# A change to a kernel

A Trainium2 kernel in raw Bass. Each change is traced through the code before it is run; then its result is given, and at the end why.

## The inputs

From the reference program:

~~~python
kernel_name = 'mk_adaln_ffn_d1_seqx_r4_a46738'
_drawn_inputs = setup_inputs
def setup_inputs(seed: int=0):
    np.random.seed(seed)
    _w = jnp.asarray
    def _rec_inputs():
        import jax
        import jax.numpy as jnp
        _rk = jax.random.key(seed)
        x = -7.109e-05 + 0.9999 * jax.random.normal(jax.random.fold_in(_rk, 1), (32, 64, 512), jnp.float32)
        _lenS = 64 - jax.random.randint(jax.random.fold_in(_rk, 7), (32,), 0, max(1, 64 // 4) + 1, jnp.int32)
        _lenS2 = 64 - jax.random.randint(jax.random.fold_in(_rk, 8), (32,), 0, max(1, 64 // 4) + 1, jnp.int32)
        itok_B_1_198 = jax.random.randint(jax.random.fold_in(_rk, 11), (32,), 1, 199, jnp.int32)
        return (x, itok_B_1_198)
    x, itok_B_1_198 = _rec_inputs()
    def _L0_cond_setup():
        import jax, jax.numpy as jnp
        import numpy as np
        B, C, T = (128, 64, 512)
        S, D = (200, 64)
        key = jax.random.key(seed)
        k1, k2, k3 = jax.random.split(key, 3)
        x = jax.random.normal(k1, (B, C, T), dtype=jnp.float32)
        conditions = jax.random.randint(k2, (B,), 0, S, dtype=jnp.int64)
        weights = jax.random.normal(k3, (S, C, D), dtype=jnp.float32) / jnp.sqrt(jnp.float32(C))
        return {'x': x, 'conditions': conditions, 'weights': weights}
    _L0_cond_all = _L0_cond_setup()
    _L0_cond_in = {k: v for k, v in _L0_cond_all.items() if k in ('weights',)}
    del _L0_cond_all
    def _L0_ffn_setup():
        import jax, jax.numpy as jnp
        import numpy as np
        B, S, D = (4, 512, 512)
        E, F, K = (8, 256, 2)
        SF = 256
        EPS = 1e-06
        def _rmsnorm(x, w, eps=EPS):
            var = jnp.mean(x * x, axis=-1, keepdims=True)
            return x * jax.lax.rsqrt(var + eps) * w
        key = jax.random.key(seed)
        ks = jax.random.split(key, 9)
        g = lambda k, shape, scale: jax.random.normal(k, shape, jnp.float32) * scale
        return {'x': g(ks[0], (B, S, D), 1.0), 'rms_weight': jnp.ones((D,), jnp.float32), 'router_w': g(ks[1], (D, E), 0.02), 'w_gate': g(ks[2], (E, D, F), 0.02), 'w_up': g(ks[3], (E, D, F), 0.02), 'w_down': g(ks[4], (E, F, D), 0.02), 'sw_gate': g(ks[5], (D, SF), 0.02), 'sw_up': g(ks[6], (D, SF), 0.02), 'sw_down': g(ks[7], (SF, D), 0.02)}
    _L0_ffn_all = _L0_ffn_setup()
    _L0_ffn_in = {k: v for k, v in _L0_ffn_all.items() if k in ('rms_weight', 'router_w', 'w_gate', 'w_up', 'w_down', 'sw_gate', 'sw_up', 'sw_down')}
    del _L0_ffn_all
    return {'x': x, 'itok_B_1_198': itok_B_1_198, 'L0_cond_weights': _L0_cond_in['weights'], 'L0_ffn_rms_weight': _L0_ffn_in['rms_weight'], 'L0_ffn_router_w': _L0_ffn_in['router_w'], 'L0_ffn_w_gate': _L0_ffn_in['w_gate'], 'L0_ffn_w_up': _L0_ffn_in['w_up'], 'L0_ffn_w_down': _L0_ffn_in['w_down'], 'L0_ffn_sw_gate': _L0_ffn_in['sw_gate'], 'L0_ffn_sw_up': _L0_ffn_in['sw_up'], 'L0_ffn_sw_down': _L0_ffn_in['sw_down']}
def setup_inputs(seed=0):
    import zlib
    import numpy as np
    out = dict(_drawn_inputs(seed))
    spreads = {'L0_ffn_rms_weight': (1.0, 0.6)}
    factors = {}
    for name, (base, spread) in spreads.items():
        noise = np.random.default_rng([zlib.crc32(name.encode()), seed]).standard_normal(out[name].shape)
        drawn = base * np.exp(spread * noise) if base else spread * noise
        out[name] = jnp.asarray(drawn.astype(out[name].dtype))
    for name, factor in factors.items():
        out[name] = (out[name] * factor).astype(out[name].dtype)
    return out
~~~

## The kernel

This version passes the check below. Parts that the changes do not touch are left out, as marked.

~~~python
from contextlib import ExitStack
import concourse.bass as bass
from concourse import mybir
from concourse.bass import IndirectOffsetOnAxis
ALU = mybir.AluOpType
ACT = mybir.ActivationFunctionType
F32 = mybir.dt.float32
F16 = mybir.dt.float16
I32 = mybir.dt.int32
U32 = mybir.dt.uint32
AX = mybir.AxisListType
P = 128
EPS = 1e-6
H_SHIFT = 11
W_SHIFT = 14
A_SHIFT = 14
EXPONENT = 0x7F800000
RSQRT_SEED = 0x5F3759DF
TINY = 1e-30
HUGE = 1e36
PARTS = ((0, 0), (0, 1), (1, 0))
def adaln_moe_kernel(nc, x, cond, cond_w, rms_w, router_w, w_gate, w_up, w_down, s_gate, s_up, s_down, out):
    B, C, D = x.shape
    S = cond_w.shape[0]
    E, F = w_gate.shape[0], w_gate.shape[2]
    TOP = 2
    NE = E + 1
    NT = B * C // P
    PB = P // C
    ST = 3
    NP = NT // 2
    DC, FC = D // P, F // P
    GU, DN = DC * 2 * F, FC * D
    WE = GU + DN
    NR = TOP * NT + E - 1
    SA = NT // 2
    R0, R1 = SA, SA + NR
    N = NT + NR
    UNROLLED = R0 + 2
    COMBINE_LAG = 4
    assert SA == NP and E == NP and (R1 - 1 - UNROLLED) % 2 == 0
    x_rows = x.rearrange("b c t -> (b c) t")
    out_rows = out.rearrange("b c t -> (b c) t")
    cond_rows = cond_w.rearrange("s c d -> (s c) d")
    h_rows = nc.dram_tensor("h_rows", (NT * P, D), F32).ap()
    odd_T = nc.dram_tensor("odd_T", (NP * P, 2 * D), F16).ap()
    y_routed = nc.dram_tensor("y_routed", (NR * P, D), F32).ap()
    base = nc.dram_tensor("base", (NP * P, D), F32).ap()
    with ExitStack() as ctx:
        def sb(name, shape, dt=F32):
            return ctx.enter_context(nc.sbuf_tensor(name, shape, dt))
        def psum(name):
            return ctx.enter_context(nc.psum_tensor(name, [P, D], F32))
        def sem(name):
            return ctx.enter_context(nc.semaphore(name))
        W_all = sb("W", [P, NE * 2 * WE + NP // 2 * D * 2], F16)
        W = W_all[:, 0:NE * 2 * WE].rearrange("p (e l w) -> p e l w", e=NE, l=2)
        Wf = W_all[:, :].bitcast(F32)
        x_odd = Wf[:, (NE - 2) * WE:(NE - 2) * WE + NP * D].rearrange("p (i d) -> p i d", d=D)
        x_even = Wf[:, (NE - 2) * WE + NP * D:(NE - 2) * WE + NT * D].rearrange("p (i d) -> p i d", d=D)
        y_mine = Wf[:, WE:WE + TOP * NT * D].rearrange("p (n k d) -> p n k d", n=NT, k=TOP)
        y_last = Wf[:, WE + TOP * NT * D:WE + (TOP * NT + NP) * D].rearrange("p (j d) -> p j d", d=D)
        stage = sb("stage", [P, ST, WE])
        h = sb("h", [P, 4, D])
        one_hot_row = h[:, :, :].rearrange("p s d -> p (s d)").bitcast(F16).rearrange("p (m s) -> p m s", s=P)
        sums_early = stage[:, 0:2, :].rearrange("p s w -> p (s w)").rearrange("p (j k d) -> p j k d", k=2, d=D)
        sums_late = h[:, :, :].rearrange("p (j k) d -> p j k d", k=2)
        JE = 2 * WE // (2 * D)
        oddT = sb("oddT", [P, 2, D], F16)
        rows = sb("rows", [P, 2, D])
        rowsT = sb("rowsT", [P, 2, 2, D], F16)
        a = sb("a", [P, 2, F])
        a_scaled = sb("a_scaled", [P, 2, F])
        silu = sb("silu", [P, 2, F])
        aT = sb("aT", [P, 2, 2, F], F16)
        y = sb("y", [P, 2, D])
        cw = sb("cw", [P, NT, C])
# ... lines 78 to 114 left out
        top = sb("top", [P, TOP, NT])
        tsum = sb("tsum", [P, NT])
        sel = sb("sel", [P, NT, E], F16)
        before = sb("before", [P, P], F16)
# ... lines 119 to 147 left out
        pG = [psum("pG0"), psum("pG1")]
        pY = [psum("pY0"), psum("pY1")]
        pH = [psum("pH0"), psum("pH1")]
        pT = [psum("pT0"), psum("pT1")]
        pC = [pG[1], pY[1], pT[0], pT[1]]
        pLogits = pH[0][:, 0:2 * E]
        pRank = pY[1][:, 0:NT * E]
        pCount = pY[1][:, NT * E:NT * E + E]
        pRows = pY[1][:, 0:NR]
        small_loaded = sem("small_loaded")
        x_loaded = [sem(f"x_loaded{g}") for g in range(3)]
# ... lines 159 to 182 left out
        wscale_ready = sem("wscale_ready")
        gu_hi_ready = sem("gu_hi_ready")
        dn_hi_ready = sem("dn_hi_ready")
        gu_lo_ready = sem("gu_lo_ready")
        dn_scaled = sem("dn_scaled")
        dn_lo_ready = sem("dn_lo_ready")
        exp_in = sem("exp_in")
        exp_out = sem("exp_out")
        sel_ready = sem("sel_ready")
        rank_ready = sem("rank_ready")
        rank_taken = sem("rank_taken")
        places_ready = sem("places_ready")
        steps_marked = sem("steps_marked")
        step_hots_ready = sem("step_hots_ready")
        row_hots_ready = sem("row_hots_ready")
        inverse_ready = sem("inverse_ready")
        rows_table = sem("rows_table")
        step_tables = sem("step_tables")
        rows_loaded = [sem("rows_loaded0"), sem("rows_loaded1")]
        gathered = [sem("gathered0"), sem("gathered1")]
        rowsT_ready = sem("rowsT_ready")
        rhi_ready = sem("rhi_ready")
        rlo_ready = sem("rlo_ready")
        gu_ready = sem("gu_ready")
        silu_ready = sem("silu_ready")
        a_ready = sem("a_ready")
        row_scales = sem("row_scales")
        as_ready = sem("as_ready")
        aT_ready = sem("aT_ready")
        ahi_ready = sem("ahi_ready")
        alo_ready = sem("alo_ready")
        down_ready = sem("down_ready")
        y_ready = sem("y_ready")
        y_stored = [sem("y_stored0"), sem("y_stored1")]
        sums_loaded = sem("sums_loaded")
        y_gathered = [sem(f"y_gathered{n}") for n in range(NT)]
        c_part = sem("c_part")
        c_done = sem("c_done")
        out_written = sem("out_written")
        block = ctx.enter_context(nc.Block())
        def stored(eng, t):
            eng.wait_ge(y_stored[t % 2], 16 * (t // 2 + 1))
        def tile_of(n):
            return n + 1 - 2 * (n % 2)
        def over_rows(ap, width):
            return ap.rearrange("p (m o) -> p m o", o=1).to_broadcast([P, ap.shape[-1], width])
        def over_choices(ap, width):
            return ap.rearrange("p (o s) -> p o s", o=1).to_broadcast([P, TOP * NT, width])
        def gu_chunk(part, c):
            return part.rearrange("p (m c f) -> p c m f", m=2, c=DC)[:, c]
        @block.sync
        def _(sp):
            sp.dma_start(cond_i[:, :], cond.rearrange("(a b) -> a b", a=1).to_broadcast([P, B])).then_inc(small_loaded, 16)
            sp.dma_start(rms[:, :], rms_w.rearrange("(p c) -> p c", c=DC)).then_inc(small_loaded, 16)
            sp.dma_start(router_raw[:, :, :], router_w.rearrange("(p c) e -> p c e", c=DC)).then_inc(small_loaded, 16)
            x_pairs = x_rows.rearrange("(j k p) t -> p j k t", k=2, p=P)
            out_pairs = out_rows.rearrange("(j k p) t -> p j k t", k=2, p=P)
            base_tiles = base.rearrange("(j p) t -> p j t", p=P)
            def load_x(g, lo, hi):
                sp.dma_start(x_even[:, lo:hi, :], x_pairs[:, lo:hi, 0, :]).then_inc(x_loaded[g], 16)
                sp.dma_start(x_odd[:, lo:hi, :], x_pairs[:, lo:hi, 1, :]).then_inc(x_loaded[g], 16)
            def load_expert(n, gate, up, down):
                s = n % ST
                sp.dma_start(stage[:, s, 0:DC * F], gate.rearrange("(p c) f -> p (c f)", c=DC)).then_inc(stage_loaded[s], 16)
                sp.dma_start(stage[:, s, DC * F:GU], up.rearrange("(p c) f -> p (c f)", c=DC)).then_inc(stage_loaded[s], 16)
                sp.dma_start(stage[:, s, GU:WE], down.rearrange("(p c) d -> p (c d)", c=FC)).then_inc(stage_loaded[s], 16)
# ... lines 249 to 255 left out
            def store_h(b, m, f):
                s = 2 * (m % 2)
                sp.wait_ge(h_ready, 2 * b + 2)
                if f:
                    sp.wait_ge(h_stored, 16 * b)
                sp.dma_start(h_rows[bass.ds(b * 2 * P, 2 * P), :].rearrange("(i p) t -> p i t", p=P),
                             h[:, s:s + 2, :]).then_inc(h_stored, 16)
            def next_weights(b):
                sp.wait_ge(gu_lo_ready, b + 1)
                sp.wait_ge(dn_lo_ready, b + 1)
                e = b + ST - 1
                load_expert(b + ST, w_gate[e], w_up[e], w_down[e])
            def store_y(t, k):
                sp.wait_ge(y_ready, t + 1)
                dst = base[t * P:(t + 1) * P, :] if isinstance(t, int) and t < R0 else y_routed[bass.ds((t - R0) * P, P), :]
                sp.dma_start(dst, y[:, k, :]).then_inc(y_stored[k], 16)
            for b in range(NP):
                store_h(b, b % 2, b)
                if b >= 3:
                    store_y(b - 3, (b - 3) % 2)
                sp.wait_ge(odd_lo_ready, b + 1)
                sp.dma_start(odd_T[b * P:(b + 1) * P, :], oddT[:, :, :].rearrange("p l d -> p (l d)")).then_inc(odd_stored, 16)
                if b + ST < NE:
                    next_weights(b)
            for t in range(NP - 3, NP):
                store_y(t, t % 2)
            def load_rows(t):
                sp.wait_ge(gu_ready, t - 1)
                sp.dma_start(rowsT[:, t % 2, :, :].rearrange("p l d -> p (l d)"),
                             odd_T[(t - R1) * P:(t - R1 + 1) * P, :]).then_inc(rows_loaded[t % 2], 16)
            sp.wait_ge(gu_lo_ready, NE)
            sp.wait_ge(dn_lo_ready, NE)
            sp.wait_ge(inverse_ready, 1)
            stored(sp, NP - 2)
            stored(sp, NP - 1)
            with sp.Fori(0, JE) as j:
                store_y(2 * j + R0, 0)
                sp.dma_start(sums_early[:, bass.ds(j, 1), 0, :], x_pairs[:, bass.ds(j, 1), 1, :]).then_inc(sums_loaded, 16)
                store_y(2 * j + (R0 + 1), 1)
                sp.dma_start(sums_early[:, bass.ds(j, 1), 1, :], base_tiles[:, bass.ds(j, 1), :]).then_inc(sums_loaded, 16)
            for j in range(JE, NP):
                store_y(2 * j + R0, 0)
                sp.dma_start(sums_late[:, j - JE, 0, :], x_pairs[:, j, 1, :]).then_inc(sums_loaded, 16)
                store_y(2 * j + R0 + 1, 1)
                sp.dma_start(sums_late[:, j - JE, 1, :], base_tiles[:, j, :]).then_inc(sums_loaded, 16)
            with sp.Fori(R0 // 2 + NP, (R1 - 5) // 2) as g:
                for k in range(2):
                    store_y(2 * g + k, k)
            sp.wait_ge(odd_stored, 16 * NP)
            for t in range(R1 - 5, N - 3):
                if t < R1:
                    store_y(t, t % 2)
                if t + 3 >= R1:
                    load_rows(t + 3)
            def store_out(n):
                sp.wait_ge(c_done, n + 1)
                j, k = n // 2, n % 2
                src = sums_early[:, j, k, :] if j < JE else sums_late[:, j - JE, k, :]
                sp.dma_start(out_pairs[:, j, 1 - k, :], src).then_inc(out_written, 16)
            for n in range(NT):
                store_out(n)
            sp.wait_ge(out_written, 16 * NT)
        @block.gpsimd
        def _(pool):
            g_ = nc.gpsimd
            small = dict(allow_small_or_imprecise_dtypes=True)
            g_.memset(ident[:, :], 0.0).then_inc(pool_done, 1)
            g_.memset(before[:, :], 1.0).then_inc(pool_done, 1)
            g_.memset(bd[:, :, :], 0.0).then_inc(pool_done, 1)
            for b in range(PB):
                pool.wait_ge(pool_done, 3 + b)
                g_.iota(row_in_c[b * C:(b + 1) * C, :], [[0, 1]], base=0, channel_multiplier=1, **small).then_inc(pool_done, 1)
            pool.wait_ge(small_loaded, 48)
            pool.wait_ge(pool_done, 3 + PB)
            g_.tensor_scalar(cond_f[:, :], cond_i[:, :], 0.0, S - 1.0, ALU.max, ALU.min).then_inc(pool_done, 1)
            pool.wait_ge(pool_done, 4 + PB)
            for b in range(PB):
                if b:
                    pool.wait_ge(idx_ready, b)
                part = slice(b * C, (b + 1) * C)
                mine = cond_f[part, :].rearrange("p (i b) -> p b i", b=PB)[:, b, :]
                g_.tensor_scalar(cond_idx[part, :], mine, float(C), row_in_c[part, 0:1],
                                 ALU.mult, ALU.add).then_inc(idx_ready, 1)
            pool.wait_ge(idx_ready, PB)
            def gather_cond(g):
                for i in range(2 * g, 2 * g + 2):
                    g_.indirect_dma_start(out=cw[:, i, :], out_offset=None, in_=cond_rows,
                                          in_offset=IndirectOffsetOnAxis(ap=cond_idx[:, i:i + 1], axis=0)
                                          ).then_inc(cw_loaded[g], 16)
# ... lines 345 to 350 left out
            def reduce_max(n, k):
                pool.wait_ge(wmax_ready, n + 1)
                pool.wait_ge(dmax_ready, n + 1)
                g_.partition_all_reduce(gmx[:, k, :], mx[:, k, :], P, bass.bass_isa.ReduceOp.max).then_inc(wgmax_ready, 1)
            def down_low(n, k, f):
                e = n
                pool.wait_ge(wscale_ready, n + 1)
                g_.tensor_scalar(down_scaled[:, :], stage[:, n % ST, GU:WE], scl[:, k, 1:2], None, ALU.mult).then_inc(dn_scaled, 1)
                pool.wait_ge(dn_hi_ready, n + 1)
                pool.wait_ge(dn_scaled, n + 1)
                g_.tensor_tensor(W[:, e, 1, GU:WE], down_scaled[:, :], W[:, e, 0, GU:WE], ALU.subtract).then_inc(dn_lo_ready, 1)
            pool.wait_ge(small_reduced, 1)
            g_.partition_all_reduce(small_gmax[:, :], small_max[:, :], P, bass.bass_isa.ReduceOp.max).then_inc(small_ready, 1)
            reduce_max(0, 0)
            g_.affine_select(out=before[:, :], in_=before[:, :], compare_op=ALU.is_gt, fill=0.0,
                             base=0, pattern=[[1, P]], channel_multiplier=-1).then_inc(const_ready, 1)
            g_.memset(ones[:, :], 1.0).then_inc(const_ready, 1)
            g_.iota(iota_row[:, :], [[1, P]], base=0, channel_multiplier=0, **small).then_inc(const_ready, 1)
            g_.iota(iota_step[:, :], [[1, NR]], base=0, channel_multiplier=0, **small).then_inc(const_ready, 1)
            g_.iota(iota_tile[:, :], [[1, NR]], base=0, channel_multiplier=0, **small).then_inc(const_ready, 1)
            g_.iota(iota_e[:, :], [[1, E]], base=0, channel_multiplier=0, **small).then_inc(const_ready, 1)
            g_.iota(token[:, :], [[P, NT]], base=0, channel_multiplier=1, **small).then_inc(const_ready, 1)
# ... lines 373 to 381 left out
            for k in range(TOP):
                mine = one_hot_step[:, k * NT:(k + 1) * NT, :]
                g_.tensor_tensor(mine, mine, over_rows(token[:, :], NR), ALU.mult).then_inc(step_hots_ready, 1)
            pool.wait_ge(rows_table, 1)
            pool.wait_ge(h_stored, 16 * NP)
            for t in range(R0, R1):
                if t >= R0 + 2:
                    pool.wait_ge(rowsT_ready, t - R0 - 1)
                g_.indirect_dma_start(out=rows[:, t % 2, :], out_offset=None, in_=h_rows,
                                      in_offset=IndirectOffsetOnAxis(ap=step_rows[:, t:t + 1], axis=0)
                                      ).then_inc(gathered[t % 2], 16)
            pool.wait_ge(down_ready, R1)
            for t in (R1 - 2, R1 - 1):
                stored(pool, t)
# ... lines 396 to 402 left out
        def _(dve):
            v = nc.vector
            links = [0]
            def link(ins):
                links[0] += 1
                ins.then_inc(dve_step, 1)
                dve.wait_ge(dve_step, links[0])
# ... lines 410 to 416 left out
            def split_router():
                dve.wait_ge(small_ready, 1)
                link(v.tensor_scalar(router_pw2[:, :], small_gmax[:, 1:2], TINY, HUGE, ALU.max, ALU.min))
                link(v.tensor_scalar(router_pw2[:, :].bitcast(U32), router_pw2[:, :].bitcast(U32), EXPONENT, None, ALU.bitwise_and))
                v.tensor_scalar(router_unscale[:, :], router_pw2[:, :], float(2.0 ** -(W_SHIFT + H_SHIFT)), None, ALU.mult)
                link(v.reciprocal(router_scl[:, :], router_pw2[:, :]))
                link(v.tensor_scalar(router_scl[:, :], router_scl[:, :], float(2 ** W_SHIFT), None, ALU.mult))
                link(v.tensor_scalar(router16[:, 0], router[:, :, :], router_scl[:, 0:1], None, ALU.mult))
                v.scalar_tensor_tensor(router16[:, 1], router[:, :, :], router_scl[:, 0:1], router16[:, 0],
                                       ALU.mult, ALU.subtract).then_inc(router_ready, 1)
            def weight_scale(n, k, e):
                dve.wait_ge(wgmax_ready, n + 1)
                v.tensor_scalar(mxc[:, 1:2], gmx[:, k, 1:2], TINY, HUGE, ALU.max, ALU.min)
                link(v.tensor_scalar(mxc[:, 0:1], gmx[:, k, 0:1], small_gmax[:, 0:1], TINY, ALU.mult, ALU.max))
                link(v.tensor_scalar(mxc[:, 0:1], mxc[:, 0:1], HUGE, None, ALU.min))
                link(v.tensor_scalar(pw2[:, :].bitcast(U32), mxc[:, :].bitcast(U32), EXPONENT, None, ALU.bitwise_and))
                v.tensor_scalar(unscale[:, 0, bass.ds(e, 1)], pw2[:, 0:1], float(2.0 ** -(W_SHIFT + H_SHIFT)), None, ALU.mult)
                v.tensor_scalar(unscale[:, 1, bass.ds(e, 1)], pw2[:, 1:2], float(2.0 ** -W_SHIFT), None, ALU.mult)
                link(v.reciprocal(inv2[:, :], pw2[:, :]))
                link(v.tensor_scalar(scl[:, k, :], inv2[:, :], float(2 ** W_SHIFT), None, ALU.mult))
                v.tensor_scalar(row_scl[:, k, :], rms[:, :], scl[:, k, 0:1], None, ALU.mult).then_inc(wscale_ready, 1)
            def down_max(n, k):
                dve.wait_ge(stage_loaded[n % ST], 48 * (n // ST + 1))
                if n >= 2:
                    dve.wait_ge(wgmax_ready, n - 1)
                v.tensor_reduce(mx[:, k, 1:2], stage[:, n % ST, GU:WE], AX.X, ALU.max, apply_absolute_value=True).then_inc(dmax_ready, 1)
            def gate_up_low(n, k, e, b=None):
                dve.wait_ge(wscale_ready, n + 1)
                for c in range(DC):
                    if b is not None:
                        norm_factors(b, (5 + c,))
                    dve.wait_ge(gu_hi_ready, DC * n + c + 1)
                    ins = v.scalar_tensor_tensor(gu_chunk(W[:, e, 1, 0:GU], c), gu_chunk(stage[:, n % ST, 0:GU], c),
                                                 row_scl[:, k, c:c + 1], gu_chunk(W[:, e, 0, 0:GU], c),
                                                 ALU.mult, ALU.subtract)
                ins.then_inc(gu_lo_ready, 1)
# ... lines 453 to 473 left out
            def odd_low(b):
                dve.wait_ge(odd_hi_ready, b + 1)
                v.tensor_tensor(oddT[:, 1, :], pH[1][:, :], oddT[:, 0, :], ALU.subtract).then_inc(odd_lo_ready, 1)
            def diagonal(i, k):
                for b in range(PB):
                    part = slice(b * C, (b + 1) * C)
                    v.tensor_copy(bd[part, k, b * C:(b + 1) * C], cw[part, i, :]).then_inc(bd_ready, 1)
            def diagonals(b, m):
                for j in range(2):
                    dve.wait_ge(cond_done, 2 * b + j + 1)
                    diagonal(2 * b + 4 + j, 2 * m + j)
            def rows_low(t, k, bank):
                dve.wait_ge(rhi_ready, t + 1)
                v.tensor_tensor(rowsT[:, k, 1, :], pH[bank][:, :], rowsT[:, k, 0, :], ALU.subtract).then_inc(rlo_ready, 1)
            def gated(t, k, f, bank):
                dve.wait_ge(silu_ready, t + 1)
                if f >= 2:
                    dve.wait_ge(as_ready, t - 1)
                one = bass.ds(t, 1)
                v.scalar_tensor_tensor(a[:, k, :], pG[bank][:, F:2 * F], step_unscale[:, 0, one], silu[:, k, :],
                                       ALU.mult, ALU.mult).then_inc(a_ready, 1)
                dve.wait_ge(a_ready, t + 1)
                v.tensor_reduce(amax[:, k:k + 1], a[:, k, :], AX.X, ALU.max, apply_absolute_value=True).then_inc(row_scales, 1)
                dve.wait_ge(row_scales, 4 * t + 1)
                v.tensor_scalar(q[:, one], amax[:, k:k + 1], TINY, float(2.0 ** -A_SHIFT), ALU.max, ALU.mult).then_inc(row_scales, 1)
                dve.wait_ge(row_scales, 4 * t + 2)
                v.reciprocal(r[:, one], q[:, one]).then_inc(row_scales, 1)
                v.tensor_tensor(y_scale[:, one], q[:, one], step_unscale[:, 1, one], ALU.mult).then_inc(row_scales, 1)
            def a_low(t, k, source):
                dve.wait_ge(ahi_ready, t + 1)
                v.tensor_tensor(aT[:, k, 1, :], source[:, 0:F], aT[:, k, 0, :], ALU.subtract).then_inc(alo_ready, 1)
            def take_base(t, k, f):
                dve.wait_ge(down_ready, t + 1)
                dve.wait_ge(row_scales, 4 * t + 4)
                if f >= 2:
                    dve.wait_ge(y_stored[k], 16 * (t // 2) if isinstance(t, int) else 8 * (t - k))
                v.scalar_tensor_tensor(y[:, k, :], pY[0][:, :], y_scale[:, bass.ds(t, 1)], x_even[:, t, :],
                                       ALU.mult, ALU.add).then_inc(y_ready, 1)
            def take_logits(b):
                dve.wait_ge(routed, b + 1)
                v.tensor_scalar(logits[:, bass.ds(2 * b, 2), :], pLogits.rearrange("p (i e) -> p i e", e=E),
                                router_unscale[:, 0:1], None, ALU.mult).then_inc(logits_taken, 1)
            def pair(b, m):
# ... lines 517 to 535 left out
                weight_scale(b + 1, 1 - m, b + 1)
            def step(t, k):
                inside = isinstance(t, int)
                if not inside or t + 1 < R1:
                    rows_low(t + 1, 1 - k, 1 - k)
                if not inside or t < N:
                    gated(t, k, 2, k)
                if not inside or (t > R0 and t <= N):
                    a_low(t - 1, 1 - k, pT[1 - k])
            def wide(ap):
                return ap.rearrange("p (i o) -> p i o", o=1).to_broadcast([P, NT, E])
            def exp_input():
                dve.wait_ge(logits_taken, NP)
                link(v.tensor_reduce(red[:, :], logits[:, :, :], AX.X, ALU.max))
                v.tensor_tensor(logits[:, :, :], logits[:, :, :], wide(red[:, :]), ALU.subtract).then_inc(exp_in, 1)
                for e in range(E):
                    ins = v.memset(prefer[:, :, e], float(E - e))
                dve.wait_ge(const_ready, 9)
                link(ins)
            def choose():
# ... lines 556 to 559 left out
                for k in range(TOP):
# ... lines 561 to 565 left out
                    if k == 0:
                        link(v.scalar_tensor_tensor(probs[:, :, :], chosen[:, k], -2.0, probs[:, :, :], ALU.mult, ALU.add))
                v.tensor_tensor(sel[:, :, :], chosen[:, 0], chosen[:, 1], ALU.add).then_inc(sel_ready, 1)
                link(v.tensor_tensor(tsum[:, :], top[:, 0, :], top[:, 1, :], ALU.add))
                link(v.reciprocal(tsum[:, :], tsum[:, :]))
                for k in range(TOP):
                    link(v.tensor_tensor(top[:, k, :], top[:, k, :], tsum[:, :], ALU.mult))
            def place():
                dve.wait_ge(rank_ready, 1)
                link(v.tensor_scalar(tiles_i[:, 0, :], pCount, float(P - 1), None, ALU.add))
                link(v.tensor_scalar(tiles_i[:, 1, :], tiles_i[:, 0, :], P.bit_length() - 1, None, ALU.logical_shift_right))
                link(v.tensor_copy(tiles_f[:, :], tiles_i[:, 1, :]))
                link(v.tensor_tensor(tiles_below[:, :, :], is_below[:, :, :],
                                     tiles_f[:, :].rearrange("p (o e) -> p o e", o=1).to_broadcast([P, E, E]), ALU.mult))
                link(v.tensor_reduce(start[:, :], tiles_below[:, :, :], AX.X, ALU.add))
                link(v.tensor_scalar(start_row[:, :], start[:, :], float(P), None, ALU.mult))
                by_tile = start_row[:, :].rearrange("p (o e) -> p o e", o=1).to_broadcast([P, NT, E])
                v.tensor_tensor(slot_e[:, :, :], pRank.rearrange("p (i e) -> p i e", e=E), by_tile, ALU.add).then_inc(rank_taken, 1)
                dve.wait_ge(rank_taken, 1)
                each = slot_e[:, :, :].rearrange("p (o i) e -> p o (i e)", o=1).to_broadcast([P, TOP, NT * E])
                flat_picks = picks[:, :, :, :].rearrange("p k i e -> p k (i e)")
                link(v.tensor_tensor(flat_picks, chosen[:, :, :, :].rearrange("p k i e -> p k (i e)"), each, ALU.mult))
                link(v.tensor_reduce(slot_f[:, :, :].rearrange("p k i -> p (k i)"),
                                     picks[:, :, :, :].rearrange("p k i e -> p (k i) e"), AX.X, ALU.add))
                link(v.tensor_copy(slot_i[:, :, :], slot_f[:, :, :]))
                flat = slot_i[:, :, :].rearrange("p k i -> p (k i)")
# ... lines 592 to 595 left out
                dve.wait_ge(h_stored, 16 * NP)
                v.tensor_tensor(one_hot_step[:, :, :], over_choices(iota_step[:, :], NR), over_rows(split_f[:, 1, :], NR),
                                ALU.is_equal).then_inc(steps_marked, 1)
                v.tensor_tensor(one_hot_row[:, :, :], over_choices(iota_row[:, :], P), over_rows(split_f[:, 0, :], P),
                                ALU.is_equal).then_inc(row_hots_ready, 1)
            def routed_rows():
                dve.wait_ge(inverse_ready, 1)
                v.tensor_copy(step_rows[:, R0:R1], pRows).then_inc(rows_table, 1)
            def tables():
                steps_over = iota_tile[:, :].rearrange("p (t o) -> p t o", o=1)
                started = is_e[:, :, 0:E - 1]
                link(v.tensor_tensor(started, steps_over.to_broadcast([P, NR, E - 1]),
                                     start[:, 1:E].rearrange("p (o e) -> p o e", o=1).to_broadcast([P, NR, E - 1]), ALU.is_ge))
                link(v.tensor_reduce(expert_f[:, :], started, AX.X, ALU.add))
                v.tensor_scalar(expert[:, R0:R1], expert_f[:, :], 1.0, None, ALU.add)
                link(v.tensor_tensor(is_e[:, :, :], expert_f[:, :].rearrange("p (t o) -> p t o", o=1).to_broadcast([P, NR, E]),
                                     iota_e[:, :].rearrange("p (o e) -> p o e", o=1).to_broadcast([P, NR, E]), ALU.is_equal))
                dve.wait_ge(dn_lo_ready, NE)
                for m in range(2):
                    ins = v.tensor_tensor(by_e[:, m], is_e[:, :, :],
                                          unscale[:, m, 1:NE].rearrange("p (o e) -> p o e", o=1).to_broadcast([P, NR, E]), ALU.mult)
                link(ins)
                v.tensor_reduce(step_unscale[:, :, R0:R1], by_e[:, :, :, :], AX.X, ALU.add).then_inc(step_tables, 1)
            def shared_unscale():
                for m in range(2):
                    for lo, hi in ((0, R0), (R1, N)):
                        ins = v.tensor_scalar(step_unscale[:, m, lo:hi], amax[:, 0:1].to_broadcast([P, hi - lo]), 0.0,
                                              unscale[:, m, 0:1], ALU.mult, ALU.add)
                link(ins)
                v.memset(amax[:, :], 0.0).then_inc(step_tables, 1)
            def combine(n):
                i, j, k = tile_of(n), n // 2, n % 2
                o = sums_early[:, j, k, :] if j < JE else sums_late[:, j - JE, k, :]
                dve.wait_ge(sums_loaded, 16 * NT)
                if n >= 1:
                    dve.wait_ge(c_done, n)
                if k == 0:
                    dve.wait_ge(y_ready, R1 + j + 1)
                    v.tensor_tensor(o, o, y_last[:, j, :], ALU.add).then_inc(c_part, 1)
                    dve.wait_ge(c_part, 3 * j + 1)
                dve.wait_ge(y_gathered[n], 32)
                v.scalar_tensor_tensor(o, y_mine[:, n, 0, :], top[:, 0, i:i + 1], o, ALU.mult, ALU.add).then_inc(c_part, 1)
                dve.wait_ge(c_part, 3 * j + 2 + k)
                v.scalar_tensor_tensor(o, y_mine[:, n, 1, :], top[:, 1, i:i + 1], o, ALU.mult, ALU.add).then_inc(c_done, 1)
            dve.wait_ge(pool_done, 3 + PB)
            link(v.memset(amax[:, :], 0.0))
            for i in range(4):
                if i % 2 == 0:
                    dve.wait_ge(cw_loaded[i // 2], 32)
                diagonal(i, i)
            norm_factors(0)
            down_max(0, 0)
            split_router()
            weight_scale(0, 0, 0)
            dve.wait_ge(const_ready, 9)
            link(v.tensor_tensor(is_below[:, :, :], iota_e[:, :].rearrange("p (e o) -> p e o", o=1).to_broadcast([P, E, E]),
                                 iota_e[:, :].rearrange("p (o e) -> p o e", o=1).to_broadcast([P, E, E]), ALU.is_gt))
            shared_unscale()
            for b in range(NP):
                pair(b, b % 2)
            exp_input()
            take_base(R0 - 3, 1, 2)
            choose()
            a_low(R0 - 2, 0, pY[0])
            place()
            gated(R0 - 1, 1, 2, 0)
            take_base(R0 - 2, 0, 2)
            routed_rows()
            a_low(R0 - 1, 1, pY[0])
            gate_up_low(NE - 1, 0, NE - 1)
            tables()
            take_base(R0 - 1, 1, 2)
            rows_low(R0, 0, 0)
            step(R0, 0)
            step(R0 + 1, 1)
            with dve.Fori(0, (R1 - 1 - UNROLLED) // 2) as g:
                for j in range(2):
                    step(2 * g + (UNROLLED + j), j)
            n = 0
            for t in range(R1 - 1, N + 1):
                step(t, t % 2)
                if t >= R1 + COMBINE_LAG:
                    for _ in range(2):
                        combine(n)
                        n += 1
            while n < NT:
                combine(n)
                n += 1
        @block.scalar
        def _(act):
            sc = nc.scalar
            def square(i, k):
                act.wait_ge(cond_done, i + 1)
                if not isinstance(i, int) or i > 0:
                    act.wait_ge(ss_ready, i)
                sc.activation(junk[:, :], pC[k][:, :], ACT.Square, accum_out=ss[:, bass.ds(i, 1)]).then_inc(ss_ready, 1)
            def normalise(b, j, m, f):
                i, k = 2 * b + j, 2 * m + j
                act.wait_ge(norm_step, 12 * (b + 1))
                if f >= 2:
                    act.wait_ge(hT_ready, i - 3)
                    act.wait_ge(h_stored, 16 * (b - 1))
                sc.activation(h[:, k, :], pC[k][:, :], ACT.Copy, scale=rstd[:, bass.ds(i, 1)]).then_inc(h_ready, 1)
            def weight_sums(n, k):
                act.wait_ge(stage_loaded[n % ST], 48 * (n // ST + 1))
                sc.activation(W[:, n, 0, 0:GU], stage[:, n % ST, 0:GU], ACT.Abs, accum_out=mx[:, k, 0:1]).then_inc(wmax_ready, 1)
            def high(n, k):
                act.wait_ge(wscale_ready, n + 1)
                for c in range(DC):
                    sc.activation(gu_chunk(W[:, n, 0, 0:GU], c), gu_chunk(stage[:, n % ST, 0:GU], c), ACT.Copy,
                                  scale=row_scl[:, k, c:c + 1]).then_inc(gu_hi_ready, 1)
                sc.activation(W[:, n, 0, GU:WE], stage[:, n % ST, GU:WE], ACT.Copy, scale=scl[:, k, 1:2]).then_inc(dn_hi_ready, 1)
            def rows_high(t, k, f, bank):
                if f >= 2:
                    act.wait_ge(gu_ready, t - 1)
                sc.activation(rowsT[:, k, 0, :], pH[bank][:, :], ACT.Copy).then_inc(rhi_ready, 1)
            def odd_high(b):
                act.wait_ge(hT_ready, 2 * b + 2)
                if b >= 1:
                    act.wait_ge(routed, b)
                    act.wait_ge(odd_stored, 16 * b)
                sc.activation(oddT[:, 0, :], pH[1][:, :], ACT.Copy).then_inc(odd_hi_ready, 1)
            def silu_gate(t, k, f, bank):
                act.wait_ge(gu_ready, t + 1)
                if f >= 2:
                    act.wait_ge(a_ready, t - 1)
                sc.activation(silu[:, k, :], pG[bank][:, 0:F], ACT.Silu, scale=step_unscale[:, 0, bass.ds(t, 1)]).then_inc(silu_ready, 1)
            def scale_rows(t, k, f):
                act.wait_ge(row_scales, 4 * t + 3)
                if f >= 2:
                    act.wait_ge(aT_ready, t - 1)
                sc.activation(a_scaled[:, k, :], a[:, k, :], ACT.Copy, scale=r[:, bass.ds(t, 1)]).then_inc(as_ready, 1)
            def a_high(t, k, f, source):
                act.wait_ge(aT_ready, t + 1)
                if f >= 2:
                    act.wait_ge(down_ready, t - 1)
                sc.activation(aT[:, k, 0, :], source[:, 0:F], ACT.Copy).then_inc(ahi_ready, 1)
            def take_y(t, k):
                act.wait_ge(down_ready, t + 1)
                act.wait_ge(row_scales, 4 * t + 4)
                last = isinstance(t, int) and t >= R1
                if not last:
                    act.wait_ge(y_stored[k], 16 * (t // 2) if isinstance(t, int) else 8 * (t - k))
                dst = y_last[:, t - R1, :] if last else y[:, k, :]
                sc.activation(dst, pY[k][:, :], ACT.Copy, scale=y_scale[:, bass.ds(t, 1)]).then_inc(y_ready, 1)
# ... lines 741 to 771 left out
            a_high(R0 - 1, 1, 2, pY[0])
            def step(t, k):
                inside = isinstance(t, int)
                if not inside or t + 1 < R1:
                    act.wait_ge(rowsT_ready, t + 2 - R0)
                    rows_high(t + 1, 1 - k, 2, 1 - k)
                if not inside or t < N:
                    silu_gate(t, k, 2, k)
                if not inside or t >= R0 + 2:
                    take_y(t - 2, k)
                if not inside or t < N:
                    scale_rows(t, k, 2)
                if not inside or (t > R0 and t <= N):
                    a_high(t - 1, 1 - k, 2, pT[1 - k])
            act.wait_ge(rowsT_ready, 1)
            rows_high(R0, 0, 2, 0)
            act.wait_ge(step_tables, 2)
            step(R0, 0)
            step(R0 + 1, 1)
            with act.Fori(0, (R1 - 1 - UNROLLED) // 2) as g:
                for j in range(2):
                    step(2 * g + (UNROLLED + j), j)
            for t in range(R1 - 1, N + 2):
                step(t, t % 2)
        @block.tensor
        def _(pe):
            t_ = nc.tensor
            pe.wait_ge(const_ready, 1)
            def condition(i, k, xt, f):
                pe.wait_ge(bd_ready, PB * (i + 1))
                if f:
                    pe.wait_ge(h_ready, i - 3)
                t_.matmul(pC[k][:, :], bd[:, k, :], xt, start=True, stop=True).then_inc(cond_done, 1)
            def transpose_h(b, j, m, f):
                pe.wait_ge(h_ready, 2 * b + j + 1)
                if f and j == 0:
                    pe.wait_ge(logits_taken, b)
                if f and j == 1:
                    pe.wait_ge(odd_lo_ready, b)
                chunks = h[:, 2 * m + j, :].rearrange("p (d c) -> p c d", c=DC)
                for c in range(DC):
                    ins = t_.transpose(pH[j][:, c * P:(c + 1) * P], chunks[:, c, :], ident[:, :])
                ins.then_inc(hT_ready, 1)
            def route(b, m):
                pe.wait_ge(rlo_ready, b + 1)
                pe.wait_ge(odd_lo_ready, b + 1)
                for j, rowT in enumerate((rowsT[:, m], oddT)):
                    for c in range(DC):
                        for n, (u, w) in enumerate(PARTS):
                            ins = t_.matmul(pLogits[:, j * E:(j + 1) * E], rowT[:, u, c * P:(c + 1) * P], router16[:, w, c, :],
                                            start=(c == 0 and n == 0), stop=(c == DC - 1 and n == 2))
                ins.then_inc(routed, 1)
            def transpose_rows(t, k):
                pe.wait_ge(gathered[k], 8 * (t - k - R0) + 16)
                pe.wait_ge(rlo_ready, t - 1)
                chunks = rows[:, k, :].rearrange("p (d c) -> p c d", c=DC)
                for c in range(DC):
                    ins = t_.transpose(pH[k][:, c * P:(c + 1) * P], chunks[:, c, :], ident[:, :])
                ins.then_inc(rowsT_ready, 1)
            def step_expert(t):
                if isinstance(t, int) and (t < R0 or t >= R1):
                    return 0
                if isinstance(t, int) and t == R0:
                    pe.wait_ge(step_tables, 2)
                return pe.value_load(expert[0:1, bass.ds(t, 1)], min_val=0, max_val=E)
            def gate_up(t, k, e, bank, taken):
                if isinstance(t, int) and t >= R1:
                    pe.wait_ge(rows_loaded[k], 16 * ((t - R1) // 2 + 1))
                else:
                    pe.wait_ge(rlo_ready, t + 1)
                if taken is not None:
                    pe.wait_ge(a_ready, taken)
                for c in range(DC):
                    for m, (u, w) in enumerate(PARTS):
                        ins = t_.matmul(pG[bank][:, :].rearrange("p (m f) -> p m f", m=2), rowsT[:, k, u, c * P:(c + 1) * P],
                                        gu_chunk(W[:, e, w, 0:GU], c),
                                        start=(c == 0 and m == 0), stop=(c == DC - 1 and m == 2))
                ins.then_inc(gu_ready, 1)
            def transpose_a(t, k, bank, free):
                pe.wait_ge(as_ready, t + 1)
                if free is not None:
                    pe.wait_ge(*free)
                chunks = a_scaled[:, k, :].rearrange("p (f c) -> p c f", c=FC)
                for c in range(FC):
                    ins = t_.transpose(bank[:, c * P:(c + 1) * P], chunks[:, c, :], ident[:, :])
                ins.then_inc(aT_ready, 1)
            def down(t, k, e, bank, taken):
                pe.wait_ge(alo_ready, t + 1)
                if taken is not None:
                    pe.wait_ge(y_ready, taken)
                for c in range(FC):
                    for m, (u, w) in enumerate(PARTS):
                        ins = t_.matmul(bank[:, :], aT[:, k, u, c * P:(c + 1) * P], W[:, e, w, GU + c * D:GU + (c + 1) * D],
                                        start=(c == 0 and m == 0), stop=(c == FC - 1 and m == 2))
                ins.then_inc(down_ready, 1)
            def pair(b, m):
                for j in range(2):
                    transpose_h(b, j, m, b)
                if b + 2 < NP:
                    if b % 2 == 0 and b < 4:
                        pe.wait_ge(x_loaded[b // 2 + 1], 32)
                    condition(2 * b + 4, 2 * m, x_even[:, b + 2, :], 1)
# ... lines 874 to 876 left out
                if b >= 1:
                    gate_up(b - 1, 1 - m, 0, 0, b - 1 if b >= 2 else None)
                if b >= 2:
                    transpose_a(b - 2, m, pY[0], (y_ready, b - 2) if b >= 3 else None)
                if b == 0:
                    pe.wait_ge(router_ready, 1)
# ... lines 883 to 893 left out
            def ranks():
                pe.wait_ge(sel_ready, 1)
                pe.wait_ge(const_ready, 9)
                flat = sel[:, :, :].rearrange("p i e -> p (i e)")
                t_.matmul(pRank, before[:, :], flat, start=True, stop=False)
                for n in range(1, NT):
                    t_.matmul(pRank[:, n * E:], ones[:, :], flat[:, 0:(NT - n) * E], start=False, stop=(n == NT - 1))
                for n in range(NT):
                    ins = t_.matmul(pCount, ones[:, :], sel[:, n, :], start=(n == 0), stop=(n == NT - 1))
                ins.then_inc(rank_ready, 1)
            def invert():
                pe.wait_ge(row_hots_ready, 1)
                pe.wait_ge(step_hots_ready, TOP)
                pe.wait_ge(rank_taken, 1)
                for m in range(TOP * NT):
                    ins = t_.matmul(pRows, one_hot_row[:, m, :], one_hot_step[:, m, :], start=(m == 0), stop=(m == TOP * NT - 1))
                ins.then_inc(inverse_ready, 1)
# ... lines 911 to 916 left out
            down(R0 - 1, 1, 0, pY[0], None)
            def step(t, k):
                inside = isinstance(t, int)
                if not inside or t + 1 < R1:
                    transpose_rows(t + 1, 1 - k)
                if not inside or t < N:
                    gate_up(t, k, step_expert(t), k, t if inside and t == R0 else t - 1)
                if not inside or t >= R0 + 2:
                    if inside and t == R0 + 3:
                        pe.wait_ge(rows_table, 1)
                    down(t - 2, k, step_expert(t - 2), pY[k], t - 2 if inside and t == R0 + 2 else t - 3)
                if not inside or (t > R0 and t <= N):
                    transpose_a(t - 1, 1 - k, pT[1 - k], (alo_ready, t - 2))
# ... lines 930 to 940 left out
_INS = ['x', 'itok_B_1_198', 'L0_cond_weights', 'L0_ffn_rms_weight', 'L0_ffn_router_w', 'L0_ffn_w_gate', 'L0_ffn_w_up',
        'L0_ffn_w_down', 'L0_ffn_sw_gate', 'L0_ffn_sw_up', 'L0_ffn_sw_down']
def kernel(**inputs):
# ... lines 944 to 949 left out
    for name in _INS:
        a = _np.ascontiguousarray(inputs[name])
        arrays[f"in_{name}_dram"] = a
        args.append(nc.dram_tensor(f"in_{name}_dram", a.shape, _mybir.dt.from_np(a.dtype), kind="ExternalInput").ap())
    shape = inputs['x'].shape
    args.append(nc.dram_tensor("out_dram", tuple(shape), _mybir.dt.float32, kind="ExternalOutput").ap())
# ... lines 956 to 959 left out
~~~

## The check

Each version is built for the chip and then run in the instruction-level simulator with its race detector on. The run must end, and the outputs must be finite and agree with the reference within bounds. A version can fail by a data race, a semaphore race, a deadlock, NaN or inf, wrong values, a read of memory that it has not written, or a refusal by the build. The simulator fills memory that was never written with NaN and refuses most reads of bytes that still belong to an earlier tile.

## Change 1, to the kernel above

~~~diff
--- before.py
+++ after.py
@@ -37,7 +37,7 @@
     R0, R1 = SA, SA + NR
     N = NT + NR
     UNROLLED = R0 + 2
-    COMBINE_LAG = 4
+    COMBINE_LAG = 3
     assert SA == NP and E == NP and (R1 - 1 - UNROLLED) % 2 == 0
     x_rows = x.rearrange("b c t -> (b c) t")
     out_rows = out.rearrange("b c t -> (b c) t")
@@ -216,14 +216,20 @@
         y_stored = [sem("y_stored0"), sem("y_stored1")]
         sums_loaded = sem("sums_loaded")
         y_gathered = [sem(f"y_gathered{n}") for n in range(NT)]
-        c_part = sem("c_part")
-        c_done = sem("c_done")
+        summed = sem("summed")
         out_written = sem("out_written")
         block = ctx.enter_context(nc.Block())
         def stored(eng, t):
             eng.wait_ge(y_stored[t % 2], 16 * (t // 2 + 1))
         def tile_of(n):
             return n + 1 - 2 * (n % 2)
+        def last_T(t):
+            j = t - R1
+            if j % 4 < 2:
+                return rows[:, j % 4, :].bitcast(F16).rearrange("p (l d) -> p l d", l=2)
+            return rowsT[:, j % 2, :, :]
+        def sum_of(j, k):
+            return sums_early[:, j, k, :] if j < JE else sums_late[:, j - JE, k, :]
         def over_rows(ap, width):
             return ap.rearrange("p (m o) -> p m o", o=1).to_broadcast([P, ap.shape[-1], width])
         def over_choices(ap, width):
@@ -280,9 +286,12 @@
             for t in range(NP - 3, NP):
                 store_y(t, t % 2)
             def load_rows(t):
-                sp.wait_ge(gu_ready, t - 1)
-                sp.dma_start(rowsT[:, t % 2, :, :].rearrange("p l d -> p (l d)"),
-                             odd_T[(t - R1) * P:(t - R1 + 1) * P, :]).then_inc(rows_loaded[t % 2], 16)
+                j = t - R1
+                if j < 2:
+                    sp.wait_ge(rowsT_ready, NR)
+                else:
+                    sp.wait_ge(gu_ready, R1 + max(0, j - 3))
+                sp.dma_start(last_T(t), odd_T[j * P:(j + 1) * P, :].rearrange("p (l d) -> p l d", l=2)).then_inc(rows_loaded[j % 2], 16)
             sp.wait_ge(gu_lo_ready, NE)
             sp.wait_ge(dn_lo_ready, NE)
             sp.wait_ge(inverse_ready, 1)
@@ -302,18 +311,21 @@
                 for k in range(2):
                     store_y(2 * g + k, k)
             sp.wait_ge(odd_stored, 16 * NP)
-            for t in range(R1 - 5, N - 3):
-                if t < R1:
-                    store_y(t, t % 2)
-                if t + 3 >= R1:
-                    load_rows(t + 3)
-            def store_out(n):
-                sp.wait_ge(c_done, n + 1)
-                j, k = n // 2, n % 2
-                src = sums_early[:, j, k, :] if j < JE else sums_late[:, j - JE, k, :]
-                sp.dma_start(out_pairs[:, j, 1 - k, :], src).then_inc(out_written, 16)
-            for n in range(NT):
-                store_out(n)
+            store_y(R1 - 5, (R1 - 5) % 2)
+            load_rows(R1)
+            load_rows(R1 + 1)
+            store_y(R1 - 4, (R1 - 4) % 2)
+            store_y(R1 - 3, (R1 - 3) % 2)
+            load_rows(R1 + 2)
+            load_rows(R1 + 3)
+            store_y(R1 - 2, (R1 - 2) % 2)
+            store_y(R1 - 1, (R1 - 1) % 2)
+            for t in range(R1 + 4, N):
+                load_rows(t)
+            for j in range(NP):
+                for k in (1, 0):
+                    sp.wait_ge(summed, 5 * j + 5 - k)
+                    sp.dma_start(out_pairs[:, j, 1 - k, :], sum_of(j, k)).then_inc(out_written, 16)
             sp.wait_ge(out_written, 16 * NT)
         @block.gpsimd
         def _(pool):
@@ -623,20 +635,21 @@
                                               unscale[:, m, 0:1], ALU.mult, ALU.add)
                 link(ins)
                 v.memset(amax[:, :], 0.0).then_inc(step_tables, 1)
-            def combine(n):
-                i, j, k = tile_of(n), n // 2, n % 2
-                o = sums_early[:, j, k, :] if j < JE else sums_late[:, j - JE, k, :]
-                dve.wait_ge(sums_loaded, 16 * NT)
-                if n >= 1:
-                    dve.wait_ge(c_done, n)
-                if k == 0:
+            def combine(j, part):
+                k, what = ((0, -1), (1, 0), (0, 0), (1, 1), (0, 1))[part]
+                o = sum_of(j, k)
+                if j == 0 and part == 0:
+                    dve.wait_ge(sums_loaded, 16 * NT)
+                if part >= 2:
+                    dve.wait_ge(summed, 5 * j + part - 1)
+                if what < 0:
                     dve.wait_ge(y_ready, R1 + j + 1)
-                    v.tensor_tensor(o, o, y_last[:, j, :], ALU.add).then_inc(c_part, 1)
-                    dve.wait_ge(c_part, 3 * j + 1)
+                    v.tensor_tensor(o, o, y_last[:, j, :], ALU.add).then_inc(summed, 1)
+                    return
+                n = 2 * j + k
                 dve.wait_ge(y_gathered[n], 32)
-                v.scalar_tensor_tensor(o, y_mine[:, n, 0, :], top[:, 0, i:i + 1], o, ALU.mult, ALU.add).then_inc(c_part, 1)
-                dve.wait_ge(c_part, 3 * j + 2 + k)
-                v.scalar_tensor_tensor(o, y_mine[:, n, 1, :], top[:, 1, i:i + 1], o, ALU.mult, ALU.add).then_inc(c_done, 1)
+                i = tile_of(n)
+                v.scalar_tensor_tensor(o, y_mine[:, n, what, :], top[:, what, i:i + 1], o, ALU.mult, ALU.add).then_inc(summed, 1)
             dve.wait_ge(pool_done, 3 + PB)
             link(v.memset(amax[:, :], 0.0))
             for i in range(4):
@@ -671,16 +684,19 @@
             with dve.Fori(0, (R1 - 1 - UNROLLED) // 2) as g:
                 for j in range(2):
                     step(2 * g + (UNROLLED + j), j)
-            n = 0
             for t in range(R1 - 1, N + 1):
-                step(t, t % 2)
-                if t >= R1 + COMBINE_LAG:
-                    for _ in range(2):
-                        combine(n)
-                        n += 1
-            while n < NT:
-                combine(n)
-                n += 1
+                j = t - R1 - COMBINE_LAG
+                if t < N:
+                    gated(t, t % 2, 2, t % 2)
+                if j >= 0:
+                    combine(j, 0)
+                a_low(t - 1, (t - 1) % 2, pT[(t - 1) % 2])
+                if j >= 0:
+                    for part in range(1, 5):
+                        combine(j, part)
+            for j in range(N + 1 - R1 - COMBINE_LAG, NP):
+                for part in range(5):
+                    combine(j, part)
         @block.scalar
         def _(act):
             sc = nc.scalar
@@ -836,14 +852,15 @@
                 return pe.value_load(expert[0:1, bass.ds(t, 1)], min_val=0, max_val=E)
             def gate_up(t, k, e, bank, taken):
                 if isinstance(t, int) and t >= R1:
-                    pe.wait_ge(rows_loaded[k], 16 * ((t - R1) // 2 + 1))
+                    pe.wait_ge(rows_loaded[(t - R1) % 2], 16 * ((t - R1) // 2 + 1))
                 else:
                     pe.wait_ge(rlo_ready, t + 1)
                 if taken is not None:
                     pe.wait_ge(a_ready, taken)
+                rowT = last_T(t) if isinstance(t, int) and t >= R1 else rowsT[:, k]
                 for c in range(DC):
                     for m, (u, w) in enumerate(PARTS):
-                        ins = t_.matmul(pG[bank][:, :].rearrange("p (m f) -> p m f", m=2), rowsT[:, k, u, c * P:(c + 1) * P],
+                        ins = t_.matmul(pG[bank][:, :].rearrange("p (m f) -> p m f", m=2), rowT[:, u, c * P:(c + 1) * P],
                                         gu_chunk(W[:, e, w, 0:GU], c),
                                         start=(c == 0 and m == 0), stop=(c == DC - 1 and m == 2))
                 ins.then_inc(gu_ready, 1)
~~~

### Trace

1. The hunks, in order.
 - `COMBINE_LAG` goes from 4 to 3.
 - `c_part` and `c_done` become one semaphore, `summed`. `last_T` and `sum_of` are new; `last_T` names `rows` and `rowsT`.
 - `load_rows`: new waits on `rowsT_ready` and `gu_ready`, new destination `last_T(t)`, semaphore `rows_loaded[j % 2]`.
 - SP tail: stores and loads reordered, and outputs wait on `summed`.
 - `combine(j, part)`: five parts per pair, with waits on `summed`, `y_ready`, `y_gathered`.
 - DVE tail loop: `gated`, `a_low` and `combine` interleaved.
 - `gate_up`: for t >= R1 it waits on `rows_loaded[(t - R1) % 2]` and reads `last_T(t)`.

2. Constants. NT = 16, NP = 8, NR = 32 + 7 = 39, R0 = 8, R1 = 47, N = 55, WE = 3072, JE = 6. The tail steps are t = 47..54, so j = 0..7. R1 is odd, so j % 2 differs from t % 2; load and wait both use j % 2, so they agree.

3. `last_T` shapes. `rows[:, j % 4, :]` is [P, 512] F32, which bitcasts to 1024 F16 and splits into [P, 2, 512]. `rowsT[:, j % 2]` is also [P, 2, 512] F16. The source `odd_T` row holds 2·512 F16, split the same way. `rowT[:, u, c * P:(c + 1) * P]` is [P, 128] in SBUF, legal for TensorE. For t < R1, `rowT = rowsT[:, k]` gives the old operand. Shapes and dtypes agree.

4. Is each destination free when its load is issued? The slots for j = 0..7 are rows0, rows1, rowsT0, rowsT1, rows0, rows1, rowsT0, rowsT1.
 - j = 0, 1: `sp.wait_ge(rowsT_ready, NR)` waits for 39, so the last `transpose_rows` (t = 46) has read `rows`, and the gathers were awaited before it.
 - j = 2, 3: `gu_ready` >= 47, so `gate_up(46)` is done. It is the last reader of rowsT0, and t = 45 was the last of rowsT1.
 - j = 4: 48, `gate_up(47)` has read rows0. j = 5: 49. j = 6: 50, `gate_up(49)` has read rowsT0. j = 7: 51.
 Every reuse follows its last reader.

5. Can the reordered SP tail wait in a circle? `store_y(42)` needs `take_y(42)`, in step 44. `load_rows(47)` needs `transpose_rows(46)`, first in PE step 45. `store_y(43)` and `store_y(44)` need steps 45 and 46. j = 2 and 3 need `gate_up(46)`, in step 46. `store_y(45)` needs `down(45)` in PE step 47, behind `gate_up(47)`, whose load j = 0 is already issued. `store_y(46)` needs step 48, whose load j = 1 is issued too. `take_y(45)` waits for `y_stored[1]` >= 352, that is 22 odd stores 1..43, all ahead. No cycle appears.

6. Does a count on `rows_loaded` still identify one load? Before, `load_rows(t)` waited on `gu_ready` t - 1, so `gate_up(t - 2)` had finished, and from the third load on that matmul had itself waited for the previous load on the same semaphore. One load per semaphore was in flight.
 Now j = 0 and j = 2 both use `rows_loaded[0]`. Between their issues SP runs `load_rows(R1 + 1)`, `store_y(43)` with `y_ready` >= 44, `store_y(44)` with `y_ready` >= 45, and `gu_ready` >= 47. `y_ready` 45 comes from `down(44)` in PE step 46, and `gu_ready` 47 from `gate_up(46)`. The first wait on `rows_loaded[0]` stands in `gate_up(47)`, in the following PE step. None of SP's waits follows the completion of load j = 0.

7. Follow that to the wait. `gate_up(47)` runs `pe.wait_ge(rows_loaded[0], 16 * (0 // 2 + 1))`, i.e. 16. Loads j = 0 and j = 2 can both be outstanding and both add to this count. The Trainium skill, DMA: Bandwidth & Descriptors, says a DMA's increment is made up of separate completions by up to 16 engines, and that two DMAs in flight sharing one semaphore can let the wait pass before the first has fully landed.
 Does issue from the same SP queue order them? That page says completion is not FIFO per issuing engine, and that the full completion semaphore is the available ordering. So 16 can be a mixture of the two loads' increments, with part of rows0 not yet landed.

8. Is it a single place? j = 1 and j = 3 share `rows_loaded[1]`, with `gate_up(48)` waiting for 16 and the same gap. For j = 4, SP waits for 48, so only `gate_up(47)` is known done; load j = 2 is first awaited by `gate_up(49)`, at 32. Loads j = 2 and j = 4 can therefore overlap on `rows_loaded[0]`. Likewise j = 5 with 3, 6 with 4, 7 with 5. Four buffers are rotated over two semaphores, which is one generation too many.

9. Do other shared counters set the same pattern? `h_stored` has `sp.wait_ge(h_stored, 16 * b)` before the next store. `gathered[k]` is reused only after `rowsT_ready` shows the earlier gather was consumed. `sums_loaded` is awaited only at its total, 16 * NT = 256. `y_stored[k]` is awaited by `take_y` before the next `y`. Those are each resolved per generation or at the full total; `rows_loaded` is not.

10. The sums. For pair j, the parts write `summed` 5j+1 to 5j+5. Part 2 waits for 5j+1 (part 0, same k = 0 tile), part 3 for 5j+2 (part 1), part 4 for 5j+3 (part 2). SP stores k = 1 at 5j+4, after part 3, and k = 0 at 5j+5, after part 4. Only DVE increments it. `sums_loaded` is awaited once, before all later combines on the same engine. Values match the old formula.

11. DVE tail. At t = 46 the old `step` did no `rows_low` since 47 < 47 is false, so `gated(46)` and `a_low(45)` lose nothing. t = 55 skips `gated` and runs `a_low(54)`. Combines run j = 0 at t = 50 to j = 5 at t = 55, then 6 and 7. `combine(0, 0)` needs `y_ready` 48, from `take_y(47)` in ACT step 49, which precedes the silu that `gated(50)` already awaited. No hang follows.

12. Weighing. Shapes, buffer reuse, the combine arithmetic and progress hold. The fault is the reuse of `rows_loaded` by a second load before the first is awaited; it is unordered in the printed code, and `gate_up(47)` is the first wait to meet it. The resulting early read of rows0 would be a consequence of that ambiguous wait, so the race detector should report a semaphore race first, at the load for j = 2 or the wait for 16.

Verdict before the run: it fails with a semaphore race (chance of passing: 8 in 100).

### Result

The version failed with a semaphore race.

~~~text
SemaphoreRace: SP (I-273) increments semaphore 155:rows_loaded0 from 16 to 32 and is not ordered after PE (I-3588)'s wait for it >= 16, which can be met by SP (I-265) (incremented it to 16) and also by this update: on hardware the wait may pass after either.
~~~

## Trying a fix

Steps 6 and 7 found it: SP (I-265) is load j = 0, SP (I-273) is load j = 2 taking `rows_loaded0` from 16 to 32, and PE (I-3588) is `gate_up(47)` waiting for 16. Each slot of `last_T` needs its own semaphore, which also mends step 8's other overlaps.

~~~diff
--- before.py
+++ after.py
@@ -199,5 +199,5 @@
         rows_table = sem("rows_table")
         step_tables = sem("step_tables")
-        rows_loaded = [sem("rows_loaded0"), sem("rows_loaded1")]
+        rows_loaded = [sem(f"rows_loaded{s}") for s in range(4)]
         gathered = [sem("gathered0"), sem("gathered1")]
         rowsT_ready = sem("rowsT_ready")
@@ -292,5 +292,5 @@
                 else:
                     sp.wait_ge(gu_ready, R1 + max(0, j - 3))
-                sp.dma_start(last_T(t), odd_T[j * P:(j + 1) * P, :].rearrange("p (l d) -> p l d", l=2)).then_inc(rows_loaded[j % 2], 16)
+                sp.dma_start(last_T(t), odd_T[j * P:(j + 1) * P, :].rearrange("p (l d) -> p l d", l=2)).then_inc(rows_loaded[j % 4], 16)
             sp.wait_ge(gu_lo_ready, NE)
             sp.wait_ge(dn_lo_ready, NE)
@@ -853,5 +853,5 @@
             def gate_up(t, k, e, bank, taken):
                 if isinstance(t, int) and t >= R1:
-                    pe.wait_ge(rows_loaded[(t - R1) % 2], 16 * ((t - R1) // 2 + 1))
+                    pe.wait_ge(rows_loaded[(t - R1) % 4], 16 * ((t - R1) // 4 + 1))
                 else:
                     pe.wait_ge(rlo_ready, t + 1)
~~~

Loads j and j + 4 now share a semaphore. Load j + 4 waits for `gu_ready` of R1 + j + 1, so `gate_up(R1 + j)` has already passed its wait for 16; the next wait there is for 32. Two semaphores are added while the change saved one, so the total should stay within the 256 on the core, of which some are reserved. The remaining risk is a later fault in the reordered tail or in `summed`, whose printed waits appear complete. Chance of passing: 88 in 100.

The patched version passed the check.

The pass confirms that one semaphore per slot of `last_T` removes the reported race, and that no second fault the check can find lay behind it; the patched version was not run on a chip. The patch cures the fault and keeps what the change set out to do: the four-slot prefetch, `COMBINE_LAG = 3` and the reordered tail all stay. It costs two semaphores, one more in total than the kernel before the change. A semaphore for each slot is one cure and not the only one: holding each load until the matmul that awaits its predecessor on the same semaphore has run would also order the increments, but would give up the four-slot prefetch.

## Why change 1 failed

An increment that a wait did not count is safe if ordered after that wait, or after the increments it counted; the second load had neither order. The message names the missing order after the wait, and the DMA page of the Trainium skill says that the early completions of a second DMA in flight can fill the count: a chip could read a partly landed `rows` buffer (not run). Before the change, `sp.wait_ge(gu_ready, t - 1)` kept each load behind the matmul that awaited its predecessor on that semaphore.

The trace in hindsight. The forecast before the run was right, and steps 6 and 7 decided it. One clause is false, without harm to the verdict: step 8 says that before j = 4 only `gate_up(47)` is known done, but SP has by then also run `store_y(46)`, whose `y_ready` 47 needs `down(46)`, behind `gate_up(48)` in PE step 48. `gate_up(48)` is therefore known done too; `gate_up(49)`, which first awaits load j = 2, is not, so the overlap stands. The further pairs in step 8 follow from the code, though the message names only `rows_loaded0`. The patched version keeps the lag of 3 and the whole tail, so its pass settles, for the checker, the doubts on buffer reuse, progress, the `summed` counts and the DVE tail in steps 4, 5, 10 and 11. Steps 4, 5, 6, 8 and 11, and the account of the fix, leaned on left-out lines: the calls that drive PE's `step` and the gathers that raise `y_gathered` are not printed.

To carry over. When a change deepens DMA prefetch by adding buffers, check for each wait on a semaphore that the loads share that every increment it does not count is ordered after that wait, or after the increments it counts; rotating four buffers over two semaphores can break this even if every buffer is free.
